# A change to a kernel

A Trainium2 kernel in raw Bass. Each change is traced through the code before it is run; then its result is given, and at the end why.

## The inputs

From the reference program:

~~~python
kernel_name = 'mk_gnn_ffn_d1_gnn_r8_48fb08'
~~~

The reference program's inputs, by name, type and shape:

~~~text
x: float32 [12500, 256]
src: int32 [200000]
dst: int32 [200000]
L0_gnn_Wl: float32 [256, 256]
L0_gnn_bl: float32 [256]
L0_gnn_Wr: float32 [256, 256]
L0_gnn_br: float32 [256]
L0_gnn_att: float32 [8, 32]
L0_gnn_bias: float32 [256]
L0_gnn_gamma: float32 [256]
L0_gnn_beta: float32 [256]
L0_ffn_W1: float32 [256, 1024]
L0_ffn_b1: float32 [1024]
L0_ffn_Wg: float32 [1024, 8]
L0_ffn_bg: float32 [8]
L0_ffn_Wd: float32 [8, 1024, 256]
L0_ffn_bd: float32 [8, 256]
~~~

## The kernel

This version passes the check below. Parts that the changes do not touch are left out, as marked.

~~~python
from contextlib import ExitStack
import concourse.bass as bass
from concourse import mybir
P = 128
F32 = mybir.dt.float32
F32R = mybir.dt.float32r
BF16 = mybir.dt.bfloat16
I32 = mybir.dt.int32
ALU = mybir.AluOpType
ACT = mybir.ActivationFunctionType
AX = mybir.AxisListType
EPS = 1e-5
NEG = -1e30
NODES, EDGES, D = 12500, 200000, 256
HEADS, HD = 8, 32
HS = HD + 1
C = 12
BLOCK = P * C
RING = 3
# ... lines 20 to 25 left out
SW = HEADS * HS + HEADS
XW = D + HEADS
def setup(nc, src, dst, src_pad, dst_pad, xr_d, st_d, rows_d, tabf_d, tabi_d):
    with ExitStack() as ctx:
        sb = lambda n, s, d=F32: ctx.enter_context(nc.sbuf_tensor(n, s, d))
        sem = lambda n: ctx.enter_context(nc.semaphore(n))
# ... lines 32 to 87 left out
            def then(ins):
                n[0] += 1
                ins.then_inc(v, 1)
                dve.wait_ge(v, n[0])
# ... lines 92 to 120 left out
def edges(nc, att, xl_d, xr_d, src_pad, dst_pad, st_d, tabf_d, tabi_d):
    with ExitStack() as ctx:
        sb = lambda n, s, d=F32: ctx.enter_context(nc.sbuf_tensor(n, s, d))
        ps = lambda n, s, d=F32: ctx.enter_context(nc.psum_tensor(n, s, d))
        sem = lambda n: ctx.enter_context(nc.semaphore(n))
# ... lines 126 to 145 left out
        consts = sem("consts2"); cz = sem("cz2"); oz = sem("oz"); attin = sem("attin")
# ... lines 147 to 165 left out
        def _(sp):
# ... lines 167 to 174 left out
            W = tab[0:1, 0, :]
# ... lines 176 to 202 left out
                def slot(k, r, u, a, b, c, ahead_idx=True, ahead_win=True):
                    if ahead_idx:
                        sp.wait_ge(xl_in[r], 16 * C * (u + 1))
                        settle()
                        load_idx(k + 3, r, extra)
                    if ahead_win:
                        q = (r + 2) % RING
                        if not (isinstance(k, int) and k == k0):
                            sp.wait_ge(xrp_made, k)
                            sp.wait_ge(rel_made, 2 * k)
                            settle()
                        load_window(k + 2, q, extra)
                    if c:
                        q = (r + 1) % RING
                        sp.wait_ge(new_made, k - 1)
                        settle()
                        sp.dma_start(st_d[rows(window(k - 2)), :], new[:, q, :]).then_inc(stored[q], 16)
                        sp.wait_ge(stored[q], 16 * (u + 1 if r >= 2 else u))
                        settle()
                    if b:
                        q = (r + 2) % RING
                        if not (isinstance(k, int) and k - 1 == k0):
                            pass
                        load_state(k - 1, q) if not (isinstance(k, int) and k - 1 == k0) else None
# ... lines 227 to 424 left out
        def _(pe):
# ... lines 426 to 435 left out
            def slot(k, r, u, a, b, c, ahead=True):
# ... lines 437 to 453 left out
                def scores(k, g, half):
                    if half == 0:
                        pe.wait_ge(s_made, 6 * k + 2 * g + 2)
                    for c_ in range(2 * half, 2 * half + 2):
                        j = 4 * g + c_
                        for h in range(2):
                            last = pe.matmul(ps_e[:, HEADS * j:HEADS * j + HEADS], s[:, h, P * j:P * j + P], att_sb[:, h, :], start=h == 0, stop=h == 1)
                    if half == 1:
                        last.then_inc(e_made, 1)
                def sums(j0, j1):
                    for j in range(j0, j1):
                        last = pe.matmul(psa[:, 0:HEADS * HS], hot[:, qc, j, :].bitcast(F32), px[:, qc, j, :, :].rearrange("p h f -> p (h f)"), start=j == 0, stop=j == C - 1)
# ... lines 466 to 497 left out
                if b:
                    pe.wait_ge(rl_made, k)
                    for j in range(C):
                        last = pe.matmul(ps_v[:, j, :, :], hot[:, qb, j, :], rh[:, j, :, :], start=True, stop=True)
# ... lines 502 to 507 left out
                if b:
                    pe.wait_ge(ml_made, k)
                    for j in range(C):
                        last = pe.matmul(ps_m[:, j, :, :], hotTb[:, qb, P * j:P * j + P], mh[:], start=True, stop=True)
# ... lines 512 to 525 left out
def project(nc, x, Wl, Wr, bl, br, att, xn_d, xl_d, xr_d):
    T = 4
    ROWS = T * P
    GROUPS = -(-NODES // ROWS)
    with ExitStack() as ctx:
        sb = lambda n, s, d=F32: ctx.enter_context(nc.sbuf_tensor(n, s, d))
        ps = lambda n, s, d=F32: ctx.enter_context(nc.psum_tensor(n, s, d))
        sem = lambda n: ctx.enter_context(nc.semaphore(n))
        xb = sb("xb", [P, 2, T, D]); xnb = sb("xnb", [P, 2, T, D]); xT = sb("xT", [P, 2, 2, ROWS])
        W = sb("W", [P, 2, 2 * D]); bias = sb("bias", [P, 2, D]); att_row = sb("att_row", [P, 2, D]); att_02 = sb("att_02", [P, 2, D])
        lr = sb("lr", [P, 2, T, 2, XW]); weighted = sb("weighted", [P, T, 2, D])
        stats = sb("stats", [P, T, 6]); mv = sb("mv", [P, 2, T, 2]); ve = sb("ve", [P, 2, T]); half = sb("half", [P, T]); rstd = sb("rstd", [P, 2, T])
        ident = sb("ident", [P, P]); ones = sb("ones", [P, P])
        psT = ps("psT", [P, 2, 2, 512]); psY = ps("psY", [P, T, 512])
        consts = sem("consts"); cones = sem("cones"); wload = sem("wload"); att_made = sem("att_made")
# ... lines 541 to 575 left out
            def slot(g, b, u):
                if not is_last(g, 1):
                    normed(g + 1, 1 - b, u + b)
                sp.wait_ge(lr_made, g + 1)
                if is_last(g, 1):
                    sp.wait_ge(lr_out[1 - b], 32 * u)
                sp.dma_start(rows(xl_d, g), lr[:, b, :, 0, :]).then_inc(lr_out[b], 16)
                sp.dma_start(rows(xr_d, g), lr[:, b, :, 1, :]).then_inc(lr_out[b], 16)
# ... lines 584 to 601 left out
            def slot(g, b, u):
                for q in range(T):
                    if q == 3 and not is_last(g, 2):
                        inverse_deviation(g + 2, b)
                    pool.wait_ge(biased, T * g + q + 1)
                    if not (isinstance(g, int) and g == 0):
                        pool.wait_ge(lr_made, g)
                    pool.tensor_tensor(weighted[:, q, :, :], lr[:, b, q, :, 0:D], att_02[:], ALU.mult).then_inc(weighted_made, 1)
            groups(pool, slot)
        @block.vector
        def _(dve):
            def statistics(g, b, u):
# ... lines 614 to 622 left out
                for q in range(T):
                    last = dve.bn_aggr(mv[:, b, q, :], stats[:, q, :])
# ... lines 625 to 627 left out
            def normalise(g, b, u):
# ... lines 629 to 632 left out
                for q in range(T):
                    last = dve.tensor_scalar(xnb[:, b, q, :], xb[:, b, q, :], mv[:, b, q, 0:1], rstd[:, b, q:q + 1], ALU.subtract, ALU.mult)
# ... lines 635 to 646 left out
            def slot(g, b, u):
                if not (isinstance(g, int) and g < 2):
                    dve.wait_ge(lr_out[b], 32 * u)
                add_bias(g, b, 0)
                if not is_last(g, 1):
                    normalise(g + 1, 1 - b, u + b)
                add_bias(g, b, 1)
                head_sums(g, b, 0)
                add_bias(g, b, 2)
                if not is_last(g, 2):
                    statistics(g + 2, b, u + 1)
                add_bias(g, b, 3)
                head_sums(g, b, 1)
                head_sums(g, b, 2)
                head_sums(g, b, 3).then_inc(lr_made, 1)
            groups(dve, slot)
        @block.scalar
        def _(act):
            def copy_turned(g, b):
                act.wait_ge(turned, g + 1)
                if not (isinstance(g, int) and g < 2):
                    act.wait_ge(y_made, T * (g - 1))
                for h in range(2):
                    act.copy(xT[:, b, h, :], psT[:, b, h, :]).then_inc(xT_made, 1)
            copy_turned(0, 0)
            def slot(g, b, u):
                if not is_last(g, 1):
                    copy_turned(g + 1, 1 - b)
            groups(act, slot)
        @block.tensor
        def _(pe):
            pe.wait_ge(consts, 2)
            def turn(g, b):
                pe.wait_ge(xn_made, g + 1)
                if not (isinstance(g, int) and g < 2):
                    pe.wait_ge(xT_made, 2 * (g - 1))
                for q in range(T):
                    for h in range(2):
                        last = pe.transpose(psT[:, b, h, P * q:P * q + P], xnb[:, b, q, P * h:P * h + P], ident[:])
                last.then_inc(turned, 1)
            turn(0, 0)
            pe.wait_ge(wload, 8 * 16)
            def slot(g, b, u):
                pe.wait_ge(xT_made, 2 * (g + 1))
                for q in range(T):
                    if q == 2 and not is_last(g, 1):
                        turn(g + 1, 1 - b)
                    if not (isinstance(g, int) and g == 0):
                        pe.wait_ge(biased, T * (g - 1) + q + 1)
                    for h in range(2):
                        last = pe.matmul(psY[:, q, :], xT[:, b, h, P * q:P * q + P], W[:, h, :], start=h == 0, stop=h == 1)
                    last.then_inc(y_made, 1)
            groups(pe, slot)
HID, EXPERTS = 1024, 8
HC = HID // P
T4 = 4
GROUP = T4 * P
GROUPS = -(-NODES // GROUP)
LAST0 = NODES - GROUP
REPEATED = (GROUPS - 1) * GROUP - LAST0
CAP = (NODES // P + 2) * P
RW = D + 4
ETILES = (NODES + EXPERTS * (P - 1)) // P
ROUTED = EXPERTS * CAP + P
NOWHERE = float(1 << 20)
def nodes(nc, x, bias, gamma, beta, W1, b1, Wg, bg, xn_d, st_d, routed_d, etab_d):
    with ExitStack() as ctx:
# ... lines 714 to 742 stand in the diff
            r0 = rows(g)
            return a[bass.ds(r0, GROUP), :].rearrange("(t p) c -> p t c", p=P)
        @block.sync
        def _(sp):
            rb = lambda a, n: a.rearrange("(o c) -> o c", o=1).to_broadcast([P, n])
            sp.dma_start(bias_r[:], rb(bias, D)).then_inc(wload, 16)
            sp.dma_start(gamma_r[:], rb(gamma, D)).then_inc(wload, 16)
            sp.dma_start(beta_r[:], rb(beta, D)).then_inc(wload, 16)
            sp.dma_start(bg_r[:], rb(bg, EXPERTS)).then_inc(wload, 16)
            sp.dma_start(w1[:], W1.rearrange("(k p) c -> p k c", p=P)).then_inc(wload, 16)
            sp.dma_start(wg[:], Wg.rearrange("(k p) c -> p k c", p=P)).then_inc(wload, 16)
            with nc.allow_non_contiguous_dma(reason="bias by hidden unit"):
                sp.dma_start(b1c[:], b1.rearrange("(k p) -> p k", p=P)).then_inc(wload, 16)
            def load(g, b):
# ... lines 757 to 773 stand in the diff
                sp.dma_start(etab_d[1, :, None], eti[0:ETILES, 1:2]).then_inc(tstored, 16)
            sp.dma_start(routed_d[EXPERTS * CAP:ROUTED, :], pad[:]).then_inc(tstored, 16)
            sp.wait_ge(tstored, 48)
        @block.gpsimd
        def _(pool):
            pool.memset(ones[:], 1.0).then_inc(cz, 1)
            pool.memset(half[:], -0.5).then_inc(consts, 1)
            pool.memset(valid[:], 1.0).then_inc(cz, 1)
            pool.iota(pid[:], [[0, 1]], base=0, channel_multiplier=1, allow_small_or_imprecise_dtypes=True).then_inc(consts, 1)
            pool.iota(nodei[:], [[P, T4]], base=0, channel_multiplier=1, allow_small_or_imprecise_dtypes=True).then_inc(consts, 1)
            pool.iota(cap0[:], [[CAP, EXPERTS]], base=0, channel_multiplier=0, allow_small_or_imprecise_dtypes=True).then_inc(consts, 1)
            pool.iota(prio[:], [[-1, EXPERTS]], base=EXPERTS, channel_multiplier=0, allow_small_or_imprecise_dtypes=True).then_inc(consts, 1)
            pool.iota(j128[:], [[0, 1]], base=0, channel_multiplier=P, allow_small_or_imprecise_dtypes=True).then_inc(consts, 1)
            pool.wait_ge(cz, 2)
            pool.affine_select(out=ident[:], in_=ones[:], compare_op=ALU.is_equal, fill=0.0, base=0, pattern=[[-1, P]], channel_multiplier=1).then_inc(consts, 1)
            pool.affine_select(out=tri[:], in_=ones[:], compare_op=ALU.is_gt, fill=0.0, base=0, pattern=[[1, P]], channel_multiplier=-1).then_inc(consts, 1)
            pool.affine_select(out=valid[:], in_=ones[:, 0:T4], compare_op=ALU.is_ge, fill=0.0, base=-REPEATED, pattern=[[P, T4]], channel_multiplier=1).then_inc(consts, 1)
            def rsqrt(g, n):
                pool.wait_ge(vp, 2 * g + n + 1)
                pool.tensor_tensor(rstd[:], ve[:], half[:], ALU.pow).then_inc(rst, 1)
            def scatter(g, b):
                pool.wait_ge(pos_done, g + 1)
                pool.sem_inc(dpassed, 1)
# ... lines 797 to 813 stand in the diff
            pool.wait_ge(padded, 16 * EXPERTS)
        @block.vector
        def _(dve):
            dve.memset(cnt[:], 0.0)
            dve.memset(before[:, 0, :], 0.0)
            dve.memset(pad[:, 0:RW - 1], 0.0)
            dve.memset(pad[:, RW - 1:RW], NOWHERE)
            dve.wait_ge(consts, 9)
            dve.wait_ge(wload, 7 * 16)
            dve.tensor_scalar(invalid[:], valid[:], -NOWHERE, NOWHERE, ALU.mult, ALU.add)
            N_STEPS, R_STEPS = [None], [None]
            def chain(s, g, total):
                n = [0]
                def then(ins, wait=True):
                    n[0] += 1
                    ins.then_inc(s, 1)
# ... lines 830 to 888 stand in the diff
                then(dve.tensor_reduce(lmax[:], ex[:], AX.X, ALU.add))
                then(dve.reciprocal(lmax[:], lmax[:]))
                then(dve.tensor_tensor(pr[:], ex[:], e3(lmax[:]), ALU.mult))
                dve.tensor_reduce(top[:], pr[:], AX.X, ALU.max).then_inc(top_done, 1)
                dve.wait_ge(top_done, g + 1)
                dve.tensor_copy(row[:, b, :, D + 2], top[:])
                dve.tensor_scalar(row[:, b, :, D + 3], nodei[:], rowbase[:, 0:1], None, ALU.add)
                then(dve.tensor_tensor(one[:], pr[:], e3(top[:]), ALU.is_equal))
                then(dve.tensor_tensor(one[:], one[:], prio[:].unsqueeze(1).to_broadcast([P, T4, EXPERTS]), ALU.mult))
                then(dve.tensor_reduce(top[:], one[:], AX.X, ALU.max))
                then(dve.tensor_tensor(one[:], prio[:].unsqueeze(1).to_broadcast([P, T4, EXPERTS]), e3(top[:]), ALU.is_equal))
                if last:
                    dve.tensor_tensor(one[:], one[:], e3(valid[:]), ALU.mult).then_inc(masked, 1)
                    dve.wait_ge(masked, 1)
# ... lines 903 to 909 stand in the diff
                dve.tensor_tensor(rk[:], rk[:], one[:], ALU.mult).then_inc(rk_s, 1)
                dve.tensor_tensor(cnt[:], cnt[:], psr[:, T4, :], ALU.add)
                dve.wait_ge(rk_s, 2 * g + 2)
                dve.tensor_reduce(posf[:], rk[:], AX.X, ALU.add).then_inc(pf_done, 1)
                dve.tensor_scalar(rowbase[:], rowbase[:], float(GROUP), None, ALU.add)
                dve.wait_ge(pf_done, g + 1)
                if last:
# ... lines 917 to 939 stand in the diff
                ins.then_inc(tstep, 1)
                dve.wait_ge(tstep, q[0])
            then(dve.tensor_scalar(nti[:], cnt[:], float(P - 1), None, ALU.add))
            then(dve.tensor_scalar(nti[:], nti[:], 7, None, ALU.arith_shift_right))
            then(dve.tensor_copy(ntf[:], nti[:]))
            then(dve.memset(w[:, 0, :], 1.0))
            then(dve.tensor_tensor_scan(w[:, 1, :], w[:, 0, :], ntf[:], 0.0, ALU.mult, ALU.add))
            then(dve.tensor_tensor(w[:, 2, :], w[:, 1, :], ntf[:], ALU.subtract))
            then(dve.tensor_scalar(w[:, 3, :], w[:, 1, :], pid[:, 0:1], None, ALU.is_gt))
            then(dve.tensor_scalar(w[:, 4, :], w[:, 2, :], pid[:, 0:1], None, ALU.is_le))
            then(dve.tensor_tensor(w[:, 3, :], w[:, 3, :], w[:, 4, :], ALU.mult))
            then(dve.tensor_scalar(w[:, 4, :], w[:, 2, :], -float(P), j128[:, 0:1], ALU.mult, ALU.add))
            then(dve.tensor_tensor(w[:, 4, :], w[:, 4, :], cap0[:], ALU.add))
            then(dve.tensor_tensor(w[:, 4, :], w[:, 4, :], w[:, 3, :], ALU.mult))
            then(dve.tensor_scalar(w[:, 5, :], prio[:], -1.0, float(EXPERTS), ALU.mult, ALU.add))
            then(dve.tensor_tensor(w[:, 5, :], w[:, 5, :], w[:, 3, :], ALU.mult))
            then(dve.tensor_reduce(red[:, 0:1], w[:, 3, :], AX.X, ALU.add))
            then(dve.tensor_reduce(red[:, 1:2], w[:, 4, :], AX.X, ALU.add))
            then(dve.tensor_reduce(et[:, 1:2], w[:, 5, :], AX.X, ALU.add))
            then(dve.tensor_scalar(red[:, 2:3], red[:, 0:1], -float(EXPERTS * CAP), float(EXPERTS * CAP), ALU.mult, ALU.add))
            then(dve.tensor_tensor(et[:, 0:1], red[:, 1:2], red[:, 2:3], ALU.add))
            then(dve.tensor_copy(eti[:], et[:]))
            then(dve.tensor_tensor(w[:, 0, :], cnt[:], cap0[:], ALU.add))
            then(dve.tensor_scalar(padpos[:], w[:, 0, :], pid[:, 0:1], None, ALU.add))
            dve.tensor_copy(red[:, 3:4], red[:, 0:1]).then_inc(tabs, 1)
        @block.scalar
        def _(act):
            act.wait_ge(wload, 7 * 16)
            def elu(g):
                act.wait_ge(neg_done, g + 1)
                act.activation(eneg[:], neg[:], ACT.Exp).then_inc(eneg_done, 1)
# ... lines 971 to 1020 stand in the diff
        ps = lambda n, s, d=F32: ctx.enter_context(nc.psum_tensor(n, s, d))
        sem = lambda n: ctx.enter_context(nc.semaphore(n))
        ring = lambda n: [sem(f"{n}{r}") for r in range(RING)]
        wd = sb("wd", [P, EXPERTS, HC, D]); bdr = sb("bdr", [P, EXPERTS, D]); w1 = sb("x_w1", [P, 2, HID]); b1c = sb("x_b1c", [P, HC])
        row = sb("x_row", [P, RING, RW]); x2 = sb("x_x2", [P, D]); x2T = sb("x_x2T", [P, RING, 2, P]); H = sb("x_H", [P, RING, HC, P])
        y = sb("x_y", [P, RING, D]); res = sb("x_res", [P, RING, D]); node = sb("x_node", [P, RING, 1], I32)
        ident = sb("x_ident", [P, P]); ones = sb("x_ones", [P, P]); tab = sb("x_tab", [1, 2, ETILES], I32)
        psx = ps("x_psx", [P, 2, 256]); psh = ps("x_psh", [P, 2, 512]); psy = ps("x_psy", [P, 3, 512])
        cz = sem("x_cz"); consts = sem("x_consts"); wload = sem("x_wload"); row_in = ring("row_in"); x2_done = sem("x_x2_done"); xT = sem("x_xT"); xT_copied = sem("x_xT_copied")
        h_made = sem("x_h_made"); gelu = sem("x_gelu"); y_made = sem("x_y_made"); y1 = sem("x_y1"); res_done = sem("x_res"); stored = ring("x_stored"); passed = sem("x_passed")
        block = ctx.enter_context(nc.Block())
        one = lambda t: slice(t, t + 1) if isinstance(t, int) else bass.ds(t, 1)
        def slots(eng, slot):
            slot(0, 0, 0, down=False)
            slot(1, 1, 0)
            slot(2, 2, 0)
            with eng.Fori(1, ETILES // RING - 1) as i:
                for r in range(RING):
                    slot(RING * i + r, r, i)
            for t in range(ETILES - RING, ETILES):
                slot(t, t % RING, t // RING, turn=t + 1 < ETILES)
            slot(ETILES, 0, ETILES // RING, up=False, turn=False)
# ... lines 1043 to 1049 left out
        def _(sp):
            sp.dma_start(tab[:], etab_d[None, :, :]).then_inc(wload, 16)
            sp.dma_start(w1[:], W1.rearrange("(k p) c -> p k c", p=P)).then_inc(wload, 16)
            with nc.allow_non_contiguous_dma(reason="bias by hidden unit"):
                sp.dma_start(b1c[:], b1.rearrange("(k p) -> p k", p=P)).then_inc(wload, 16)
            sp.dma_start(bdr[:], bd.rearrange("(o e) d -> o e d", o=1).to_broadcast([P, EXPERTS, D])).then_inc(wload, 16)
            for e in range(EXPERTS):
                sp.dma_start(wd[:, e, :, :], Wd[e, :, :].rearrange("(k p) c -> p k c", p=P)).then_inc(wload, 16)
            sp.wait_ge(wload, 16 * 12)
            def step(t, r, u):
                first = sp.value_load(tab[0:1, 0, one(t)], min_val=0, max_val=ROUTED - P)
                if not (isinstance(u, int) and u == 0):
                    sp.wait_ge(res_done, t - 2)
                    sp.sem_inc(passed, 1)
                sp.dma_start(row[:, r, :], routed_d[bass.ds(first, P), :]).then_inc(row_in[r], 16)
            run(sp, step)
        @block.gpsimd
        def _(pool):
# ... lines 1068 to 1070 left out
            def step(t, r, u):
                pool.wait_ge(res_done, t + 1)
                pool.sem_inc(passed, 1)
                pool.indirect_dma_start(out[:, :], bass.IndirectOffsetOnAxis(node[:, r, :], 0), res[:, r, :], None, bounds_check=NODES - 1, oob_is_err=False).then_inc(stored[r], 16)
# ... lines 1075 to 1097 left out
            def slot(t, r, u, up=True, turn=True, down=True):
                if turn:
                    normal(t + 1, (r + 1) % RING, u + 1 if r == 2 else u)
                if down:
                    finish(t - 1, (r + 2) % RING, u - 1 if r == 0 else u)
            slots(dve, slot)
        @block.scalar
        def _(act):
            act.wait_ge(wload, 16 * 12)
            def copy_turned(t, r):
                act.wait_ge(xT, t + 1)
                act.copy(x2T[:, r, :, :], psx[:, :, 0:P]).then_inc(xT_copied, 1)
            copy_turned(0, 0)
            def slot(t, r, u, up=True, turn=True, down=True):
                if up:
                    for half in range(2):
                        act.wait_ge(h_made, 2 * t + half + 1)
                        for c in range(HC // 2):
                            last = act.activation(H[:, r, HC // 2 * half + c, :], psh[:, half, P * c:P * c + P], ACT.Gelu, bias=b1c[:, HC // 2 * half + c:HC // 2 * half + c + 1])
                        last.then_inc(gelu, 1)
                if turn:
                    copy_turned(t + 1, (r + 1) % RING)
            slots(act, slot)
        @block.tensor
        def _(pe):
            pe.wait_ge(wload, 16 * 12)
            pe.wait_ge(consts, 1)
            def project_down(t, r, e, c0, c1):
# ... lines 1126 to 1130 left out
                for c in range(c0, c1):
                    last = pe.matmul(psy[:, r, 0:D], H[:, r, c, :], wd[:, bass.ds(e, 1), c, :].rearrange("p o d -> p (o d)"), start=c == 0, stop=c == HC - 1)
                if c1 == HC:
                    last.then_inc(y_made, 1)
            def turn_rows(t, r):
# ... lines 1136 to 1138 left out
                for h in range(2):
                    last = pe.transpose(psx[:, h, 0:P], x2[:, P * h:P * h + P], ident[:])
                last.then_inc(xT, 1)
            def hidden(t, r, half):
                if not (isinstance(t, int) and t == 0):
                    pe.wait_ge(gelu, 2 * t + half - 1)
                for c in range(HC // 2):
                    for h in range(2):
                        at = P * (HC // 2 * half + c)
                        last = pe.matmul(psh[:, half, P * c:P * c + P], w1[:, h, at:at + P], x2T[:, r, h, :], start=h == 0, stop=h == 1)
                last.then_inc(h_made, 1)
            turn_rows(0, 0)
            def slot(t, r, u, up=True, turn=True, down=True):
                if down:
                    e = pe.value_load(tab[0:1, 1, one(t - 1)], min_val=0, max_val=EXPERTS - 1)
                if up:
                    pe.wait_ge(xT_copied, t + 1)
                    hidden(t, r, 0)
                    hidden(t, r, 1)
                if down:
                    project_down(t - 1, (r + 2) % RING, e, 0, HC // 2)
                if turn:
                    turn_rows(t + 1, (r + 1) % RING)
                if down:
                    project_down(t - 1, (r + 2) % RING, e, HC // 2, HC)
# ... lines 1164 to 1199 left out
~~~

## The check

Each version is built for the chip and then run in the instruction-level simulator with its race detector on. The run must end, and the outputs must be finite and agree with the reference within bounds. A version can fail by a data race, a semaphore race, a deadlock, NaN or inf, wrong values, a read of memory that it has not written, or a refusal by the build. The simulator fills memory that was never written with NaN and refuses most reads of bytes that still belong to an earlier tile.

## Change 1, to the kernel above

~~~diff
--- before.py
+++ after.py
@@ -714,29 +714,42 @@
         sb = lambda n, s, d=F32: ctx.enter_context(nc.sbuf_tensor(n, s, d))
         ps = lambda n, s, d=F32: ctx.enter_context(nc.psum_tensor(n, s, d))
         sem = lambda n: ctx.enter_context(nc.semaphore(n))
-        stb = sb("n_st", [P, 2, T4, SW]); xnb = sb("n_xn", [P, 2, T4, D]); xb = sb("n_x", [P, 2, T4, D])
-        rden = sb("rden", [P, T4, HEADS]); z = sb("z", [P, T4, D]); neg = sb("neg", [P, T4, D]); eneg = sb("eneg", [P, T4, D])
+        stb = sb("n_st", [P, RING, T4, SW]); xnb = sb("n_xn", [P, RING, T4, D]); xb = sb("n_x", [P, RING, T4, D]); znorm = sb("znorm", [P, T4, D]); scaled = sb("scaled", [P, T4, D])
+        rden = sb("rden", [P, T4, HEADS]); z = sb("z", [P, T4, D]); y = sb("n_y", [P, T4, D]); neg = sb("neg", [P, T4, D]); eneg = sb("eneg", [P, T4, D])
         stats = sb("n_stats", [P, T4, 6]); mv = sb("n_mv", [P, T4, 2]); ve = sb("n_ve", [P, T4]); rstd = sb("n_rstd", [P, T4])
-        row = sb("row", [P, 2, T4, RW]); x2n = sb("x2n", [P, T4, D]); x2T = sb("x2T", [P, 2, GROUP]); H = sb("H", [P, HC, GROUP])
+        row = sb("row", [P, RING, T4, RW]); x2n = sb("x2n", [P, T4, D]); x2T = sb("x2T", [P, 2, GROUP]); H = sb("H", [P, HC, GROUP])
         bias_r = sb("bias_r", [P, D]); gamma_r = sb("gamma_r", [P, D]); beta_r = sb("beta_r", [P, D]); bg_r = sb("bg_r", [P, EXPERTS])
         w1 = sb("w1", [P, 2, HID]); b1c = sb("b1c", [P, HC]); wg = sb("wg", [P, HC, EXPERTS])
         lg = sb("lg", [P, T4, EXPERTS]); lmax = sb("lmax", [P, T4]); ex = sb("ex", [P, T4, EXPERTS]); pr = sb("pr", [P, T4, EXPERTS])
         one = sb("one_hot", [P, T4, EXPERTS]); before = sb("before", [P, T4 + 1, EXPERTS]); cnt = sb("cnt", [P, EXPERTS]); cap0 = sb("cap0", [P, EXPERTS])
-        prio = sb("prio", [P, EXPERTS]); top = sb("top", [P, T4]); rk = sb("rk", [P, T4, EXPERTS]); posf = sb("posf", [P, T4]); posi = sb("posi", [P, 2, T4], I32)
+        prio = sb("prio", [P, EXPERTS]); top = sb("top", [P, T4]); rk = sb("rk", [P, T4, EXPERTS]); posf = sb("posf", [P, T4]); posi = sb("posi", [P, RING, T4], I32)
         valid = sb("valid", [P, T4]); invalid = sb("invalid", [P, T4]); half = sb("n_half", [P, T4]); ident = sb("n_ident", [P, P]); ones = sb("n_ones", [P, P]); tri = sb("tri", [P, P])
         pid = sb("pid", [P, 1]); nodei = sb("nodei", [P, T4])
         j128 = sb("n_j128", [P, 1]); nti = sb("nti", [P, EXPERTS], I32); ntf = sb("ntf", [P, EXPERTS]); w = sb("n_w", [P, 6, EXPERTS]); red = sb("n_red", [P, 4]); et = sb("et", [P, 2]); eti = sb("eti", [P, 2], I32)
         pad = sb("pad", [P, RW]); padpos = sb("padpos", [P, EXPERTS], I32)
-        psx = ps("psx", [P, 2, GROUP]); psh = ps("psh", [P, 2, GROUP]); psl_ = ps("psl", [P, 512]); psr_ = ps("psr", [P, 512])
+        psx = ps("psx", [P, 2, GROUP]); psh = ps("psh", [P, 4, GROUP]); psl_ = ps("psl", [P, 512]); psr_ = ps("psr", [P, 512])
         psl = psl_[:, 0:T4 * EXPERTS].rearrange("p (t e) -> p t e", e=EXPERTS); psr = psr_[:, 0:(T4 + 1) * EXPERTS].rearrange("p (t e) -> p t e", e=EXPERTS)
-        cz = sem("n_cz"); consts = sem("n_consts"); wload = sem("n_wload"); loaded = [sem("n_loaded0"), sem("n_loaded1")]
+        cz = sem("n_cz"); consts = sem("n_consts"); wload = sem("n_wload"); loaded = [sem(f"n_loaded{q}") for q in range(RING)]; xnb_done = sem("xnb_done"); zn_done = sem("zn_done"); scaled_done = sem("scaled_done"); shifted = sem("shifted")
         x1_done = sem("x1_done"); z_done = sem("z_done"); vp = sem("n_vp"); rst = sem("n_rst"); neg_done = sem("neg_done"); eneg_done = sem("eneg_done"); x2_done = sem("x2_done")
-        xT = sem("n_xT"); xT_copied = sem("xT_copied"); h_made = sem("h_made"); gelu_done = sem("gelu_done"); l_made = sem("l_made"); lm_done = sem("lm_done"); ex_done = sem("ex_done")
-        hot_done = sem("n_hot_done"); r_made = sem("r_made"); pos_done = sem("pos_done"); scattered = [sem("scattered0"), sem("scattered1")]; passed = sem("n_passed"); dpassed = sem("n_dpassed")
+        xT = sem("n_xT"); xT_copied = sem("xT_copied"); h_made = sem("h_made"); gelu_done = sem("gelu_done"); l_made = sem("l_made"); l_part = sem("l_part"); lm_done = sem("lm_done"); ex_done = sem("ex_done")
+        hot_done = sem("n_hot_done"); r_made = sem("r_made"); pos_done = sem("pos_done"); scattered = [sem(f"scattered{q}") for q in range(RING)]; passed = sem("n_passed"); dpassed = sem("n_dpassed")
         rowbase = sb("rowbase", [P, 1]); dpassed2 = sem("n_dpassed2"); top_done = sem("top_done"); masked = sem("masked"); masked2 = sem("masked2"); rk_s = sem("rk_step"); pf_done = sem("pf_done")
-        link_s = sem("node_step"); route_s = sem("route_step"); tabs = sem("n_tabs"); padded = sem("padded"); tstep = sem("tstep"); tstored = sem("tstored")
+        link_s = sem("node_step"); lg_done = sem("lg_done"); route_s = sem("route_step"); tabs = sem("n_tabs"); padded = sem("padded"); tstep = sem("tstep"); tstored = sem("tstored")
         block = ctx.enter_context(nc.Block())
         bro = lambda v, s: v.to_broadcast(s)
+        def slots(eng, first, slot):
+            first()
+            for g in range(RING):
+                slot(g, g, 0, route=g >= 1)
+            with eng.Fori(1, (GROUPS - 1) // RING) as i:
+                for b in range(RING):
+                    slot(RING * i + b, b, i)
+            slot(GROUPS - 1, (GROUPS - 1) % RING, (GROUPS - 1) // RING, ahead=False)
+            slot(GROUPS, GROUPS % RING, GROUPS // RING, hidden=False, ahead=False)
+        def after(b, u):
+            return ((b + 1) % RING, u + 1 if b == RING - 1 else u)
+        def previous(b, u):
+            return ((b - 1) % RING, u - 1 if b == 0 else u)
         def rows(g):
             return LAST0 if isinstance(g, int) and g == GROUPS - 1 else g * GROUP
         def grouped(a, g):
@@ -757,17 +770,16 @@
                 sp.dma_start(stb[:, b, :, :], grouped(st_d, g)).then_inc(loaded[b], 16)
                 sp.dma_start(xnb[:, b, :, :], grouped(xn_d, g)).then_inc(loaded[b], 16)
                 sp.dma_start(xb[:, b, :, :], grouped(x, g)).then_inc(loaded[b], 16)
-            load(0, 0)
-            load(1, 1)
-            with sp.Fori(0, (GROUPS - 3) // 2) as i:
-                for b in range(2):
-                    g = 2 * i + b
+            for g in range(RING):
+                load(g, g)
+            with sp.Fori(0, (GROUPS - 4) // RING) as i:
+                for b in range(RING):
+                    g = RING * i + b
                     sp.wait_ge(x1_done, g + 1)
                     sp.sem_inc(passed, 1)
-                    load(g + 2, b)
-            for g in range((GROUPS - 3) // 2 * 2, GROUPS - 2):
-                sp.wait_ge(x1_done, g + 1)
-                load(g + 2, g % 2)
+                    load(g + RING, b)
+            sp.wait_ge(x1_done, GROUPS - RING)
+            load(GROUPS - 1, (GROUPS - 1) % RING)
             sp.wait_ge(tabs, 1)
             with nc.allow_non_contiguous_dma(reason="a table row"):
                 sp.dma_start(etab_d[0, :, None], eti[0:ETILES, 0:1]).then_inc(tstored, 16)
@@ -797,17 +809,35 @@
                 for t in range(T4):
                     pool.indirect_dma_start(routed_d[:, :], bass.IndirectOffsetOnAxis(posi[:, b, t:t + 1], 0), row[:, b, t, :], None,
                                             bounds_check=ROUTED - 1, oob_is_err=False).then_inc(scattered[b], 16)
-            rsqrt(0, 0)
-            rsqrt(0, 1)
-            with pool.Fori(0, (GROUPS - 1) // 2) as i:
-                for b in range(2):
-                    rsqrt(2 * i + b + 1, 0)
-                    rsqrt(2 * i + b + 1, 1)
-                    scatter(2 * i + b, b)
-            scatter(GROUPS - 1, 0)
+            def add_node_bias(g, b, u):
+                pool.wait_ge(loaded[b], 48 * (u + 1))
+                pool.tensor_tensor(xnb[:, b, :, :], xnb[:, b, :, :], bias_r[:].unsqueeze(1).to_broadcast([P, T4, D]), ALU.add).then_inc(xnb_done, 1)
+            def scale_shift(g):
+                pool.wait_ge(zn_done, g + 1)
+                pool.tensor_tensor(scaled[:], znorm[:], gamma_r[:].unsqueeze(1).to_broadcast([P, T4, D]), ALU.mult).then_inc(scaled_done, 1)
+                pool.wait_ge(scaled_done, g + 1)
+                pool.tensor_tensor(z[:], scaled[:], beta_r[:].unsqueeze(1).to_broadcast([P, T4, D]), ALU.add).then_inc(shifted, 1)
+            def first():
+                pool.wait_ge(wload, 7 * 16)
+                add_node_bias(0, 0, 0)
+                rsqrt(0, 0)
+                scale_shift(0)
+                rsqrt(0, 1)
+                add_node_bias(1, 1, 0)
+            def slot(g, b, u, hidden=True, ahead=True, route=True):
+                if ahead:
+                    rsqrt(g + 1, 0)
+                    scale_shift(g + 1)
+                if route:
+                    scatter(g - 1, previous(b, u)[0])
+                if ahead:
+                    rsqrt(g + 1, 1)
+                    if not (isinstance(g, int) and g + 2 >= GROUPS):
+                        add_node_bias(g + 2, *after(*after(b, u)))
+            slots(pool, first, slot)
             pool.wait_ge(tabs, 1)
-            pool.wait_ge(scattered[0], 16 * T4 * ((GROUPS + 1) // 2))
-            pool.wait_ge(scattered[1], 16 * T4 * (GROUPS // 2))
+            for q in range(RING):
+                pool.wait_ge(scattered[q], 16 * T4 * len(range(q, GROUPS, RING)))
             for e in range(EXPERTS):
                 pool.indirect_dma_start(routed_d[:, :], bass.IndirectOffsetOnAxis(padpos[:, e:e + 1], 0), pad[:, :], None,
                                         bounds_check=ROUTED - 1, oob_is_err=False).then_inc(padded, 16)
@@ -830,59 +860,65 @@
                     if wait:
                         dve.wait_ge(s, total * g + n[0])
                 return then, n
-            NT = 11
-            def node(g, b, u):
+            def lg_step(g):
+                dve.wait_ge(l_made, g + 1)
+                dve.tensor_tensor(lg[:], psl, bg_r[:].unsqueeze(1).to_broadcast([P, T4, EXPERTS]), ALU.add).then_inc(lg_done, 1)
+            def moments(g, src, k):
+                for t in range(T4):
+                    ins = dve.bn_stats(stats[:, t, :], src[:, t, :])
+                ins.then_inc(z_done, 1)
+                dve.wait_ge(z_done, 4 * g + 2 * k + 1)
+                dve.sem_inc(dpassed2, 1)
+                for t in range(T4):
+                    ins = dve.bn_aggr(mv[:, t, :], stats[:, t, :])
+                ins.then_inc(z_done, 1)
+                dve.wait_ge(z_done, 4 * g + 2 * k + 2)
+                dve.tensor_scalar(ve[:], mv[:, :, 1], EPS, None, ALU.add).then_inc(vp, 1)
+            NT = 7
+            def node_start(g, b, u, logits):
                 then, n = chain(link_s, g, NT)
                 heads = lambda v: v.rearrange("p t (h f) -> p t h f", f=HS)
                 acc = heads(stb[:, b, :, 0:HEADS * HS])
-                f3 = lambda v: v.unsqueeze(1).to_broadcast([P, T4, D])
                 dve.wait_ge(loaded[b], 48 * (u + 1))
                 then(dve.tensor_scalar(rden[:], acc[:, :, :, HD], 0.0, None, ALU.is_equal))
                 then(dve.tensor_tensor(rden[:], rden[:], acc[:, :, :, HD], ALU.add))
                 then(dve.reciprocal(rden[:], rden[:]))
-                then(dve.tensor_tensor(z[:].rearrange("p t (h f) -> p t h f", f=HD), acc[:, :, :, 0:HD], rden[:].unsqueeze(3).to_broadcast([P, T4, HEADS, HD]), ALU.mult))
-                then(dve.tensor_tensor(z[:], z[:], f3(bias_r[:]), ALU.add))
-                then(dve.tensor_tensor(z[:], z[:], xnb[:, b, :, :], ALU.add))
-                def moments(src, k):
-                    for t in range(T4):
-                        ins = dve.bn_stats(stats[:, t, :], src[:, t, :])
-                    ins.then_inc(z_done, 1)
-                    dve.wait_ge(z_done, 4 * g + 2 * k + 1)
-                    dve.sem_inc(dpassed2, 1)
-                    for t in range(T4):
-                        ins = dve.bn_aggr(mv[:, t, :], stats[:, t, :])
-                    ins.then_inc(z_done, 1)
-                    dve.wait_ge(z_done, 4 * g + 2 * k + 2)
-                    dve.tensor_scalar(ve[:], mv[:, :, 1], EPS, None, ALU.add).then_inc(vp, 1)
-                    dve.wait_ge(rst, 2 * g + k + 1)
-                moments(z, 0)
+                then(dve.tensor_tensor(y[:].rearrange("p t (h f) -> p t h f", f=HD), acc[:, :, :, 0:HD], rden[:].unsqueeze(3).to_broadcast([P, T4, HEADS, HD]), ALU.mult))
+                dve.wait_ge(xnb_done, g + 1)
+                then(dve.tensor_tensor(y[:], y[:], xnb[:, b, :, :], ALU.add))
+                if logits:
+                    lg_step(g - 2)
+                moments(g, y, 0)
+                dve.wait_ge(rst, 2 * g + 1)
                 for t in range(T4):
-                    ins = dve.tensor_scalar(z[:, t, :], z[:, t, :], mv[:, t, 0:1], rstd[:, t:t + 1], ALU.subtract, ALU.mult)
-                then(ins)
-                then(dve.tensor_tensor(z[:], z[:], f3(gamma_r[:]), ALU.mult))
-                then(dve.tensor_tensor(z[:], z[:], f3(beta_r[:]), ALU.add))
+                    ins = dve.tensor_scalar(znorm[:, t, :], y[:, t, :], mv[:, t, 0:1], rstd[:, t:t + 1], ALU.subtract, ALU.mult)
+                ins.then_inc(zn_done, 1)
+            def node_middle(g, b, u):
+                dve.wait_ge(shifted, g + 1)
                 dve.tensor_scalar(neg[:], z[:], 0.0, None, ALU.min).then_inc(neg_done, 1)
                 if not (isinstance(u, int) and u == 0):
                     dve.wait_ge(scattered[b], 16 * T4 * u)
-                then(dve.scalar_tensor_tensor(out=row[:, b, :, 0:D], in0=z[:], scalar=0.0, in1=xb[:, b, :, :], op0=ALU.max, op1=ALU.add))
+                dve.scalar_tensor_tensor(out=row[:, b, :, 0:D], in0=z[:], scalar=0.0, in1=xb[:, b, :, :], op0=ALU.max, op1=ALU.add).then_inc(link_s, 1)
+            def node_end(g, b, u):
+                dve.wait_ge(link_s, NT * g + 6)
                 dve.wait_ge(eneg_done, g + 1)
                 dve.scalar_tensor_tensor(out=row[:, b, :, 0:D], in0=eneg[:], scalar=-1.0, in1=row[:, b, :, 0:D], op0=ALU.add, op1=ALU.add).then_inc(x1_done, 1)
                 dve.wait_ge(x1_done, g + 1)
-                moments(row[:, b, :, 0:D], 1)
+                moments(g, row[:, b, :, 0:D], 1)
+                dve.wait_ge(rst, 2 * g + 2)
                 dve.tensor_copy(row[:, b, :, D], mv[:, :, 0])
-                then(dve.tensor_copy(row[:, b, :, D + 1], rstd[:]))
+                dve.tensor_copy(row[:, b, :, D + 1], rstd[:]).then_inc(link_s, 1)
+                dve.wait_ge(link_s, NT * g + 7)
                 if not (isinstance(g, int) and g == 0):
                     dve.wait_ge(xT, g)
                 for t in range(T4):
                     ins = dve.tensor_scalar(x2n[:, t, :], row[:, b, t, 0:D], mv[:, t, 0:1], rstd[:, t:t + 1], ALU.subtract, ALU.mult)
                 ins.then_inc(x2_done, 1)
-                assert n[0] == NT, n
-            RT = 10
-            def route(g, b, last=False):
+            RT = 9
+            def choose(g, b, last=False):
                 then, n = chain(route_s, g, RT)
                 e3 = lambda v: v.unsqueeze(2).to_broadcast([P, T4, EXPERTS])
-                dve.wait_ge(l_made, g + 1)
-                then(dve.tensor_tensor(lg[:], psl, bg_r[:].unsqueeze(1).to_broadcast([P, T4, EXPERTS]), ALU.add))
+                dve.wait_ge(lg_done, g + 1)
                 then(dve.tensor_reduce(lmax[:], lg[:], AX.X, ALU.max))
                 dve.tensor_tensor(lg[:], lg[:], e3(lmax[:]), ALU.subtract).then_inc(lm_done, 1)
                 dve.wait_ge(ex_done, g + 1)
@@ -903,7 +939,10 @@
                 for t in range(T4):
                     dve.tensor_tensor(before[:, t + 1, :], before[:, t, :], one[:, t, :], ALU.add).then_inc(hot_done, 1)
                     dve.wait_ge(hot_done, 4 * g + t + 1)
+                assert n[0] == RT - 1, n
+            def place(g, b, last=False):
                 dve.wait_ge(r_made, g + 1)
+                then = lambda ins: (ins.then_inc(route_s, 1), dve.wait_ge(route_s, RT * (g + 1)))
                 then(dve.tensor_tensor(rk[:], psr[:, 0:T4, :], cnt[:].unsqueeze(1).to_broadcast([P, T4, EXPERTS]), ALU.add))
                 dve.tensor_tensor(rk[:], rk[:], cap0[:].unsqueeze(1).to_broadcast([P, T4, EXPERTS]), ALU.add).then_inc(rk_s, 1)
                 dve.wait_ge(rk_s, 2 * g + 1)
@@ -917,23 +956,32 @@
                     dve.tensor_tensor(posf[:], posf[:], invalid[:], ALU.add).then_inc(masked, 1)
                     dve.wait_ge(masked, 2)
                 dve.tensor_copy(posi[:, b, :], posf[:]).then_inc(pos_done, 1)
-                assert n[0] == RT, n
             dve.memset(rowbase[:], 0.0)
-            node(0, 0, 0)
-            node(1, 1, 0)
-            route(0, 0)
-            with dve.Fori(1, (GROUPS - 1) // 2) as i:
-                node(2 * i, 0, i)
-                route(2 * i - 1, 1)
-                node(2 * i + 1, 1, i)
-                route(2 * i, 0)
-            k = (GROUPS - 1) // 2
-            node(2 * k, 0, k)
-            route(2 * k - 1, 1)
-            dve.wait_ge(pos_done, GROUPS - 1)
-            dve.memset(rowbase[:], float(LAST0)).then_inc(masked2, 1)
-            dve.wait_ge(masked2, 1)
-            route(2 * k, 0, last=True)
+            def first():
+                node_start(0, 0, 0, False)
+                node_middle(0, 0, 0)
+                node_end(0, 0, 0)
+            def slot(g, b, u, hidden=True, ahead=True, route=True):
+                nb, nu = after(b, u)
+                pb = previous(b, u)[0]
+                last = isinstance(g, int) and g == GROUPS
+                if last:
+                    dve.wait_ge(pos_done, GROUPS - 1)
+                    dve.memset(rowbase[:], float(LAST0)).then_inc(masked2, 1)
+                    dve.wait_ge(masked2, 1)
+                if ahead:
+                    node_start(g + 1, nb, nu, route)
+                elif route:
+                    lg_step(g - 1)
+                if route:
+                    choose(g - 1, pb, last)
+                if ahead:
+                    node_middle(g + 1, nb, nu)
+                if route:
+                    place(g - 1, pb, last)
+                if ahead:
+                    node_end(g + 1, nb, nu)
+            slots(dve, first, slot)
             q = [0]
             def then(ins):
                 q[0] += 1
@@ -971,50 +1019,87 @@
             def softmax(g):
                 act.wait_ge(lm_done, g + 1)
                 act.activation(ex[:], lg[:], ACT.Exp).then_inc(ex_done, 1)
-            def hidden(g):
+            def copy_turned(g):
                 act.wait_ge(xT, g + 1)
+                if not (isinstance(g, int) and g == 0):
+                    act.wait_ge(h_made, HC * g)
                 act.copy(x2T[:], psx[:]).then_inc(xT_copied, 1)
-                for c in range(HC):
-                    act.wait_ge(h_made, HC * g + c + 1)
-                    act.activation(H[:, c, :], psh[:, c % 2, :], ACT.Gelu, bias=b1c[:, c:c + 1]).then_inc(gelu_done, 1)
-            elu(0)
-            with act.Fori(0, (GROUPS - 1) // 2) as i:
-                for b in range(2):
-                    hidden(2 * i + b)
-                    elu(2 * i + b + 1)
-                    softmax(2 * i + b)
-            hidden(GROUPS - 1)
-            softmax(GROUPS - 1)
+            def gelu(g, c):
+                act.wait_ge(h_made, HC * g + c + 1)
+                if not (isinstance(g, int) and g == 0):
+                    act.wait_ge(l_part, HC * (g - 1) + c + 1)
+                act.activation(H[:, c, :], psh[:, c % 4, :], ACT.Gelu, bias=b1c[:, c:c + 1]).then_inc(gelu_done, 1)
+            def first():
+                elu(0)
+                copy_turned(0)
+            def slot(g, b, u, hidden=True, ahead=True, route=True):
+                if hidden:
+                    gelu(g, 0)
+                    gelu(g, 1)
+                if route:
+                    softmax(g - 1)
+                if hidden:
+                    for c in range(2, 5):
+                        gelu(g, c)
+                if ahead:
+                    elu(g + 1)
+                if hidden:
+                    for c in range(5, HC):
+                        gelu(g, c)
+                if ahead:
+                    copy_turned(g + 1)
+            slots(act, first, slot)
         @block.tensor
         def _(pe):
             pe.wait_ge(consts, 9)
             pe.wait_ge(wload, 7 * 16)
-            def step(g):
+            def turn(g):
                 pe.wait_ge(x2_done, g + 1)
+                if not (isinstance(g, int) and g == 0):
+                    pe.wait_ge(xT_copied, g)
                 for h in range(2):
                     for t in range(T4):
                         last = pe.transpose(psx[:, h, P * t:P * t + P], x2n[:, t, P * h:P * h + P], ident[:])
                 last.then_inc(xT, 1)
-                pe.wait_ge(xT_copied, g + 1)
-                for c in range(HC):
-                    if not (isinstance(g, int) and g == 0 and c < 2):
-                        pe.wait_ge(gelu_done, HC * g + c - 1)
-                    pe.matmul(psh[:, c % 2, :], w1[:, 0, P * c:P * c + P], x2T[:, 0, :], start=True, stop=False)
-                    pe.matmul(psh[:, c % 2, :], w1[:, 1, P * c:P * c + P], x2T[:, 1, :], start=False, stop=True).then_inc(h_made, 1)
-                pe.wait_ge(gelu_done, HC * g + HC)
+            def up(g, c):
+                if not (isinstance(g, int) and g == 0 and c < 4):
+                    pe.wait_ge(gelu_done, HC * g + c - 3)
+                pe.matmul(psh[:, c % 4, :], w1[:, 0, P * c:P * c + P], x2T[:, 0, :], start=True, stop=False)
+                pe.matmul(psh[:, c % 4, :], w1[:, 1, P * c:P * c + P], x2T[:, 1, :], start=False, stop=True).then_inc(h_made, 1)
+            def logits(g, c):
+                pe.wait_ge(gelu_done, HC * g + c + 1)
+                if c == 0 and not (isinstance(g, int) and g == 0):
+                    pe.wait_ge(lg_done, g)
                 for t in range(T4):
-                    for c in range(HC):
-                        last = pe.matmul(psl[:, t, :], H[:, c, P * t:P * t + P], wg[:, c, :], start=c == 0, stop=c == HC - 1)
-                last.then_inc(l_made, 1)
+                    last = pe.matmul(psl[:, t, :], H[:, c, P * t:P * t + P], wg[:, c, :], start=c == 0 and t == 0, stop=c == HC - 1, skip_group_check=True)
+                last.then_inc(l_part, 1)
+                if c == HC - 1:
+                    pe.sem_inc(l_made, 1)
+            def ranks(g):
                 pe.wait_ge(hot_done, 4 * g + 4)
+                if not (isinstance(g, int) and g == 0):
+                    pe.wait_ge(pos_done, g)
                 flat = lambda v: v.rearrange("p t e -> p (t e)")
                 pe.matmul(flat(psr[:, 0:T4, :]), tri[:], flat(one[:]), start=True, stop=False, skip_group_check=True)
                 pe.matmul(flat(psr[:, 0:T4, :]), ones[:], flat(before[:, 0:T4, :]), start=False, stop=True, skip_group_check=True)
                 pe.matmul(psr[:, T4, :], ones[:], before[:, T4, :], start=True, stop=True, skip_group_check=True).then_inc(r_made, 1)
-            step(0)
-            with pe.Fori(0, (GROUPS - 1) // 2) as i:
-                step(2 * i + 1)
-                step(2 * i + 2)
+            def slot(g, b, u, hidden=True, ahead=True, route=True):
+                if hidden:
+                    pe.wait_ge(xT_copied, g + 1)
+                    up(g, 0)
+                    for c in range(1, 5):
+                        up(g, c)
+                        logits(g, c - 1)
+                if route:
+                    ranks(g - 1)
+                if hidden:
+                    for c in range(5, HC):
+                        up(g, c)
+                        if c == HC - 1 and ahead:
+                            turn(g + 1)
+                        logits(g, c - 1)
+                    logits(g, HC - 1)
+            slots(pe, lambda: turn(0), slot)
 def experts(nc, W1, b1, Wd, bd, routed_d, etab_d, out):
     with ExitStack() as ctx:
         sb = lambda n, s, d=F32: ctx.enter_context(nc.sbuf_tensor(n, s, d))
~~~

### Trace

1. Diff in order.
- Buffers: `stb`, `xnb`, `xb`, `row`, `posi` go to three slots. `znorm`, `scaled`, `y` are new. `psh` goes from 2 to 4 banks. `loaded` and `scattered` become rings. New semaphores are `xnb_done`, `zn_done`, `scaled_done`, `shifted`, `l_part`, `lg_done`.
- New `slots`, `after` and `previous` drive every compute engine.
- SP: three loads ahead, `Fori(0, (GROUPS - 4) // RING)`, and one last load.
- GpSimd: takes over the node bias and gamma/beta, with scatter one slot later.
- Vector: node split into start, middle and end; route split into `lg_step`, `choose`, `place`; `NT` 7, `RT` 9.
- Scalar: `gelu` per chunk, with `copy_turned` ahead.
- Tensor: `turn`, `up`, `logits`, `ranks`; `psl` is accumulated chunk-outer with one `start`.

2. Constants. GROUP = 4·128 = 512 and GROUPS = ceil(12500/512) = 25. `slots` runs g = 0, 1, 2, then `Fori(1, 8)`, then 24 and 25. The untouched `slots` of experts has a Fori ending at `ETILES // RING - 1` followed by the tail from `ETILES - RING`, so the end is exclusive. The body covers i = 1..7, that is g = 3..23.

3. Space. PSUM: psx 2 + psh 4 + psl 1 + psr 1 = 8 banks, exactly full. SBUF: the large tiles come to about 112 KB per partition, far below 208 KiB.

4. SP loads. Static loads 0, 1, 2; the Fori has (25-4)//3 = 7 trips, g = 0..20, loading 3..23; then `sp.wait_ge(x1_done, GROUPS - RING)` = 22 and load 24 into slot 0. Load 24 replaces group 21, whose `x1_done` is 22, so the reuse is ordered. Totals: slot 0 holds 0, 3, ..., 24 (9 loads, 432); slot 1 holds 1, 4, ..., 22 (8 loads, 384); slot 2 holds 2, ..., 23 (8 loads, 384).

5. Vector counts. `node_start` has five `then` calls (rden twice, reciprocal, y twice), `node_middle` adds the sixth and `node_end` the seventh; the waits `NT * g + 6` and `+ 7` agree. `choose` has lmax max, lmax add, reciprocal, pr, one, one, top, one = 8 = `RT - 1`; `place` adds the ninth.

6. Can GpSimd overwrite `z` or `scaled` too early? `scale_shift(g+1)` waits for `zn_done` g+2, which Vector posts after its `node_middle(g)` reads of `z`. `znorm` is rewritten only after `node_middle` has waited for `shifted`, which follows the multiply that reads it. These orders hold.

7. `row` reuse. In slot 2, `node_middle(3)` has nb = 0, nu = 1 and waits for `scattered[0]` 64. GpSimd runs `scatter(0)` in slot 1, so the value arrives. A middle trip, slot 10 (b = 1, u = 3): `node_middle(11)` has nb = 2, nu = 3 and waits for 192, from groups 2, 5, 8. `scatter(8)` is in slot 9.

8. `psl` with one start. The c = 0, t = 0 matmul clears the bits of the whole bank across all four quadrants, since M = 128. For t = 1..3, start is False on clear bits, which overwrites; later chunks add. The Trainium skill's PSUM page describes this as a legal idiom for disjoint columns. `psl` reuse waits for `lg_done` g, posted by `lg_step(g-1)` in Vector slot g, ahead of any need for `logits(g, 0)`.

9. `l_made`. The last matmul carries `l_part`, and `pe.sem_inc(l_made, 1)` follows with no wait between them. Vector reads `psl` after `dve.wait_ge(l_made, g + 1)`. The Trainium skill's PSUM page says a sequencer-only increment waits for dispatch of earlier instructions, not their completion. If this increment is of that kind, the read of `psl` may meet the final matmuls. How the builder lowers `sem_inc` is not shown, so this stays a possible race.

10. Do the engines wait in a circle mid-run? In slot g, Tensor does `up` 0..4 and `logits` 0..3, then `ranks(g-1)`, which needs `hot_done` from `choose(g-1)`. That needs `softmax(g-1)`, placed after `gelu(g, 1)`. `turn(g+1)` needs `node_end(g+1)`, which needs `elu(g+1)` after `gelu(g, 4)` and rsqrt after `scatter(g-1)`; the latter needs `place(g-1)`, which needs `ranks(g-1)`. `copy_turned(g+1)` wants `h_made` 8(g+1), and `up(g, 7)` comes before `turn`. No cycle appears.

11. `add_node_bias` first trips. `first` does groups 0 and 1. Slot 0 does `add_node_bias(2, 2, 0)`, waiting for `loaded[2]` 48. Slot 1 (b = 1, u = 0): `after` gives (2,0), then (0,1): group 3, `loaded[0]` 96, the second load of slot 0. A middle trip, i = 4, b = 0, g = 12: (1,4), then (2,4): group 14, `loaded[2]` 240, its fifth load. Both correct.

12. Last trip, i = 7, b = 2, g = 23. Does the guard stop group 25? It reads `if not (isinstance(g, int) and g + 2 >= GROUPS)`. Inside the Fori, g is `RING * i + b`, a run-time value, so `isinstance` is False and the call is always emitted. `after(2, 7)` = (0, 8), `after(0, 8)` = (1, 8). The call waits `pool.wait_ge(loaded[1], 48 * (8 + 1))` = 432. Step 4 gives `loaded[1]` a final value of 384; nothing else increments it, and SP has no load after 24.

13. Consequence. GpSimd stays at that wait after `rsqrt(24, 1)`. `scatter(23)` and `scatter(24)` never run, nor do the pad scatters. Vector can finish group 24, since its rsqrts were issued before the stall, but the node block never ends. No timing changes this.

14. The other engines at g = 23: Vector `node_start(24)` uses (0, 8) and waits for `loaded[0]` 432, which is met. Tensor `turn(24)` and Scalar `elu(24)` address group 24, which exists. Only the two-ahead access of GpSimd passes the end.

15. Ranking. The wait for 432 on a semaphore that stops at 384 is certain on every schedule. The `l_made` increment would be met earlier, but it rests on how that increment is lowered and timed. The forecast is that the run hangs with GpSimd at the bias step for a nonexistent group 25; a data race at `psl` is the second possibility.

Verdict before the run: it deadlocks (chance of passing: 3 in 100).

### Result

The version failed with a data race.

~~~text
PsumBankConflict: PSUM bank conflict (core 0): DVE READ(psl) and the earlier PE WRITE(psl) both use PSUM bank 6, partitions 0-31, and nothing orders them: the earlier instruction is PE instruction #15116 and engine DVE is only synchronized with PE instructions through #15100.
Prior Instruction I-9569 :  PE Matmult out=[dt.float32@psl_set+24:[[512, 128], [1, 8]]] in=[dt.float32@wg_set+56:[[64, 128], [1, 8]], dt.float32@H_set+3968:[[4096, 128], [1, 128]]] start_tensor_calc=False stop_tensor_calc=True tile_size=(128, 128) tile_position=(0, 0)  update:S[l_part]++1
Current Instruction I-8324 : DVE TensorTensor wait:S[l_made]>=1 out=[dt.float32@lg_set:[[32, 128], [1, 32]]] in=[dt.float32@psl_set:[[512, 128], [1, 32]], dt.float32@bg_r_set:[[8, 128], [0, 4], [1, 8]]] op=AluOpType.add  update:S[lg_done]++1
~~~

## Trying a fix

Step 9 found this: PE I-9569, the t = 3, c = 7 `logits` write, increments only `l_part`; DVE I-8324 waits for `l_made` >= 1 and reads `psl` in bank 6. The reader must wait for `l_part`. Step 12's certain wait for `loaded[1]` 432 is mended by peeling g = 21..23.

~~~diff
--- before.py
+++ after.py
@@ -742,7 +742,9 @@
             for g in range(RING):
                 slot(g, g, 0, route=g >= 1)
-            with eng.Fori(1, (GROUPS - 1) // RING) as i:
+            with eng.Fori(1, (GROUPS - 1) // RING - 1) as i:
                 for b in range(RING):
                     slot(RING * i + b, b, i)
+            for g in range(RING * ((GROUPS - 1) // RING - 1), GROUPS - 1):
+                slot(g, g % RING, g // RING)
             slot(GROUPS - 1, (GROUPS - 1) % RING, (GROUPS - 1) // RING, ahead=False)
             slot(GROUPS, GROUPS % RING, GROUPS // RING, hidden=False, ahead=False)
@@ -862,5 +864,5 @@
                 return then, n
             def lg_step(g):
-                dve.wait_ge(l_made, g + 1)
+                dve.wait_ge(l_part, HC * (g + 1))
                 dve.tensor_tensor(lg[:], psl, bg_r[:].unsqueeze(1).to_broadcast([P, T4, EXPERTS]), ALU.add).then_inc(lg_done, 1)
             def moments(g, src, k):
@@ -1074,6 +1076,4 @@
                     last = pe.matmul(psl[:, t, :], H[:, c, P * t:P * t + P], wg[:, c, :], start=c == 0 and t == 0, stop=c == HC - 1, skip_group_check=True)
                 last.then_inc(l_part, 1)
-                if c == HC - 1:
-                    pe.sem_inc(l_made, 1)
             def ranks(g):
                 pe.wait_ge(hot_done, 4 * g + 4)
~~~

Each group adds HC = 8 to `l_part`, on its matmuls, so `HC * (g + 1)` covers every `psl` write of group g; `lg_done` holds back the next. The Fori now covers g = 3..20, and integer slots 21..23 let the guard drop group 25, while group 24 still meets `loaded[0]` 432. Counts and buffers stay unchanged. A further race or a wrong value in the reordered node block, hidden by the early stop, is the remaining risk. Chance of passing: 83 in 100.

The patched version passed the check.

The run confirms that the patched version completes with correct outputs; it was not run on a chip. The patch cures both faults, though the peeling was never tested without the `l_part` wait. Slots 21 to 23 become static, and `l_made` stays declared but unused.

## Why change 1 failed

The deciding rule is from the Trainium skill's PSUM page: an increment that signals completion must ride on the producing engine instruction, or on a drain, because a sequencer-only one waits for dispatch, not completion. The printed code does not show how `sem_inc` is lowered; the message fits that class. Before the change, `last.then_inc(l_made, 1)` rode on the final matmul and protected the read.

The t = 3 matmul carries `l_part` for each chunk, and matmuls complete in program order, so a count of 8 per group covers all of `psl`.

The second fault's rule is that a wait must not ask for more than all the increments to its semaphore; an `isinstance` guard cannot stop a call whose g is a run-time value.

A chip would be exposed to the race too if `sem_inc` is such a sequencer-only increment: the same page describes `PSUM_COLLISION` with wrong reads, and an early read could also miss the last sums (not run).

The trace in hindsight. Step 9 quoted the right lines and the right rule, then left it as "a possible race" that rests on lowering and timing. Step 15 ranked the hang above it as certain. The race detector asks whether anything orders the pair, not whether the timing happens to go wrong. The pair occurs at group 0, whereas the hang needs g = 23, so the race is met first.

The hang of steps 12 and 13 recounts correctly: 48·9 = 432 against 48·8 = 384 on `loaded[1]`, for a group 25 that does not exist. No run showed it, since the race stopped the version first and the patched version no longer makes that call. The SBUF figure in step 3 and the eight PSUM banks also hold.

To carry over. When a change signals a finished engine result with a separate `sem_inc` after the producing instruction, check whether the consumer's wait reaches, directly or through other waits, an increment that fires only once the last producing instruction has completed. If it does not, rank the race by the first group that meets it, ahead of a hang in a late loop trip.
